# A change to a kernel

A Trainium2 kernel in raw Bass. Each change is traced through the code before it is run; then its result is given, and at the end why.

## The inputs

From the reference program:

~~~python
kernel_name = 'mk_recurrent_d4_jaxref_r8_f28c00'
~~~

The reference program's inputs, by name, type and shape:

~~~text
L0_attn_x: float32 [16, 512, 128]
L0_attn_Wq: float32 [128, 128]
L0_attn_Wk: float32 [128, 128]
L0_attn_Wv: float32 [128, 128]
L0_attn_Wo: float32 [128, 128]
L0_ffn_expert_embeddings: float32 [8, 128]
L0_ffn_first_linear: float32 [8, 256, 128]
L0_ffn_second_linear: float32 [8, 128, 256]
L1_attn_Mq: float32 [128, 512]
L1_attn_Mk: float32 [128, 512]
L1_attn_Mv: float32 [128, 128]
L1_ffn_wqkv: float32 [2, 128, 1536]
L1_ffn_q_scale: float32 [2, 64]
L1_ffn_k_scale: float32 [2, 64]
L1_ffn_wo: float32 [2, 512, 128]
L1_ffn_ln_g: float32 [2, 128]
L1_ffn_ln_b: float32 [2, 128]
L1_ffn_w1: float32 [2, 128, 682]
L1_ffn_b1: float32 [2, 682]
L1_ffn_w2: float32 [2, 341, 128]
L1_ffn_b2: float32 [2, 128]
L2_attn_Wqkv: float32 [384, 128]
L2_attn_bqkv: float32 [384]
L2_attn_Wpre: float32 [16, 16]
L2_attn_Wpost: float32 [16, 16]
L2_attn_Wout: float32 [128, 128]
L2_attn_bout: float32 [128]
L2_ffn_Wg: float32 [8, 128]
L2_ffn_bg: float32 [8]
L2_ffn_W1: float32 [8, 64, 128]
L2_ffn_W2: float32 [8, 128, 64]
L3_attn_W: float32 [128, 384]
L3_ffn_wg_red: float32 [16, 128]
L3_ffn_wg: float32 [8, 16]
L3_ffn_w1: float32 [8, 128, 512]
L3_ffn_b1: float32 [8, 512]
L3_ffn_w2: float32 [8, 512, 128]
L3_ffn_b2: float32 [8, 128]
~~~

## The kernel

This version passes the check below. Parts that the changes do not touch are left out, as marked.

~~~python
import math
from contextlib import ExitStack
import numpy as np
import concourse.bass as bass
from concourse import mybir
F32 = mybir.dt.float32
BF16 = mybir.dt.bfloat16
ALU = mybir.AluOpType
ACT = mybir.ActivationFunctionType
AX = mybir.AxisListType
P = 128
D = 128
T = 512
NC = T // P
# ... lines 15 to 19 left out
class Chain:
    def __init__(self, eng, sem):
        self.eng, self.sem, self.n = eng, sem, 0
    def restart(self):
        self.eng.sem_clear(self.sem)
        self.n = 0
    def __call__(self, ins):
        self.n += 1
        ins.then_inc(self.sem, 1)
        self.eng.wait_ge(self.sem, self.n)
class Rows:
    def __init__(self, nc, ctx, tag, x_dram):
        def sb(name, shape, dt=F32):
            return ctx.enter_context(nc.sbuf_tensor(f"{tag}_{name}", shape, dt))
        def sem(name):
            return nc.alloc_semaphore(f"{tag}_{name}")
        self.nc = nc
        self.x_dram = x_dram.rearrange("b (c p) d -> b p c d", p=P)
# ... lines 38 to 43 left out
        self.xn = sb("xn", [P, NC, D])
        self.xT = sb("xT", [D, T])
# ... lines 46 to 50 left out
        self.xn_ready = sem("xn_ready")
        self.xn_turned = sem("xn_turned")
        self.xT_ready = sem("xT_ready")
    def load(self, sp, b, at):
        sp.wait_ge(self.x_free, b + 1)
        sp.dma_start(self.x[:], self.x_dram[at]).then_inc(self.x_loaded, 16)
    def before_loop(self, dve):
        dve.memset(self.half[:], -0.5).then_inc(self.half_ready, 1)
        dve.memset(self.stats[:], 0.0).then_inc(self.x_free, 1)
    def root(self, pool, b):
        pool.wait_ge(self.half_ready, 1)
        pool.wait_ge(self.var_ready, b + 1)
        pool.tensor_tensor(self.rstd[:], self.var_eps[:], self.half[:], ALU.pow).then_inc(self.rstd_ready, 1)
    def moments_of(self, dve, chain, b):
        dve.wait_ge(self.x_loaded, b * 16 + 16)
        for c in range(NC):
            last = dve.bn_stats(self.stats[:, c, :], self.x[:, c, :])
        chain(last)
        for c in range(NC):
            last = dve.bn_aggr(self.moments[:, c, :], self.stats[:, c, :])
        chain(last)
        dve.tensor_scalar(self.var_eps[:], self.moments[:, :, 1], EPS, None, ALU.add).then_inc(self.var_ready, 1)
    def normalise(self, dve, b):
        dve.wait_ge(self.rstd_ready, b + 1)
        for c in range(NC):
            last = dve.tensor_scalar(self.xn[:, c, :], self.x[:, c, :], self.moments[:, c, 0:1],
                                     self.rstd[:, c:c + 1], ALU.subtract, ALU.mult)
            last.then_inc(self.xn_ready, 1)
        dve.wait_ge(self.xn_ready, b * NC + NC)
        dve.sem_inc(self.x_free, 1)
    def turn(self, pe, bank, ident, b):
        pe.wait_ge(self.xn_ready, b * NC + NC)
        for c in range(NC):
            last = pe.transpose(bank[:, c * P:(c + 1) * P], self.xn[:, c, :], ident[:])
        last.then_inc(self.xn_turned, 1)
# ... lines 86 to 88 left out
def attention_phase(nc, dram, tag, kind, x_dram, s_dram, batches):
    H = 1 if kind == "triu" else 16
    DH = D // H
    U = NC * H
    causal, mixed, triu = kind == "causal", kind == "mixed", kind == "triu"
    with nc.cleanup_on_exit(), ExitStack() as ctx:
        def sb(name, shape, dt=F32):
            return ctx.enter_context(nc.sbuf_tensor(f"{tag}_{name}", shape, dt))
        def sem(name):
            return nc.alloc_semaphore(f"{tag}_{name}")
        def ps(name):
            return ctx.enter_context(nc.psum_tensor(f"{tag}_{name}_ps", [P, 512], F32))
        rows = Rows(nc, ctx, tag, x_dram)
        ident = sb("ident", [P, P])
        n_w = {"causal": 3, "mixed": 5, "triu": 3}[kind]
        w_in = sb("w_in", [D, n_w, D])
        qT, kT = sb("qT", [D, T]), sb("kT", [D, T])
        v = sb("v", [P, NC, H, 32] if causal else [P, NC, D])
        NS = 3 if causal else 2
        probs = sb("probs", [P, NS, T])
        RT = 8 if causal else 2
        probsT = sb("probsT", [P, RT, T])
        neg_max = sb("neg_max", [P, NS])
        row_sum = sb("row_sum", [P, U])
        inv_sum = sb("inv_sum", [P, U])
        o = sb("o", [P, NC, D])
        s_out = sb("s_out", [P, NC, D])
        if not triu:
            w_out = sb("w_out", [D, D])
            oT = sb("oT", [D, T])
# ... lines 119 to 124 left out
        if mixed:
            b_in = sb("b_in", [D, 4])
            b_v = sb("b_v", [P, D])
            b_out = sb("b_out", [P, D])
            cos, sin = sb("cos", [D, T]), sb("sin", [D, T])
            cos_part, sin_part = sb("cos_part", [D, T]), sb("sin_part", [D, T])
            post = sb("post", [P, H, D])
            v_post = sb("v_post", [P, H, NC, D])
# ... lines 133 to 136 left out
        scores_ps = [ps(f"scores{n}") for n in range(NS)]
# ... lines 138 to 142 left out
        weights = sem("weights")
        pads = sem("pads")
        mask_ready = sem("mask_ready")
        projected = sem("projected")
        q_ready, k_ready, v_ready = sem("q_ready"), sem("k_ready"), sem("v_ready")
        v_post_ready = sem("v_post_ready")
        q_head_ready = sem("q_head_ready")
        scores_ready = sem("scores_ready")
        max_ready = sem("max_ready")
        probs_ready = sem("probs_ready")
        probs_turned = sem("probs_turned")
# ... lines 154 to 158 left out
        oT_ready = sem("oT_ready")
        y_ready = sem("y_ready")
        s_ready = sem("s_ready")
        s_stored = sem("s_stored")
        s_free = sem("s_free")
        dve_chain = sem("dve_chain")
        loads = [(ident[:], dram["ident"])]
# ... lines 166 to 177 left out
        SCORE_SCALE = 1.0 / math.sqrt(DH)
        MOMENTS, NORMALISE, TURN = (1, 2, 2) if triu else (U - 24, U - 20, U - 16)
        TURN_BEFORE = (TURN - 8) // H
        NG = U // 4
        s_rows = s_dram.rearrange("b (c p) d -> b p c d", p=P)
        used = (lambda c: (c + 1) * P) if causal else (lambda c: T)
        block = ctx.enter_context(nc.Block())
        @block.sync
        def _(sp):
            for dst, src in loads:
                sp.dma_start(dst, src).then_inc(weights, 16)
            rows.load(sp, 0, 0)
            with sp.Fori(0, batches) as b:
                rows.load(sp, b + 1, (b + 1) % batches)
                sp.wait_ge(s_ready, b + 1)
                sp.dma_start(s_rows[b], s_out[:]).then_inc(s_stored, 16)
                sp.wait_ge(s_stored, b * 16 + 16)
                sp.sem_inc(s_free, 1)
        @block.gpsimd
        def _(pool):
# ... lines 198 to 221 left out
        def _(act):
            def keep_projections(b):
                act.wait_ge(projected, b * 3 + 1)
                act.activation(qT[:], q_ps[:], ACT.Copy,
                               scale=(SCORE_SCALE if triu else 1.0)).then_inc(q_ready, 1)
# ... lines 227 to 239 left out
            with act.Fori(0, batches) as b:
                def exps(u):
                    c, h = divmod(u, H)
                    act.wait_ge(max_ready, b * U + (u + 1))
                    if u >= NS:
                        act.wait_ge(probs_turned, b * U + (u - NS + 1))
                    src = masked[:, u % 2, :] if triu else scores_ps[u % NS][:, 0:used(c)]
                    act.activation(probs[:, u % NS, 0:used(c)], src, ACT.Exp, bias=neg_max[:, u % NS:u % NS + 1],
                                   scale=1.0, accum_out=row_sum[:, u:u + 1]).then_inc(probs_ready, 1)
# ... lines 249 to 271 left out
        def _(dve):
# ... lines 273 to 298 left out
            with dve.Fori(0, batches) as b:
                chain.restart()
                def row_max(u):
# ... lines 302 to 312 left out
                    dve.tensor_reduce(neg_max[:, u % NS:u % NS + 1], src, AX.X, ALU.max,
                                      negate=True).then_inc(max_ready, 1)
# ... lines 315 to 326 left out
                def take_chunk(c):
# ... lines 328 to 330 left out
                    dve.tensor_tensor(o[:, c, :].rearrange("p (h d) -> p h d", h=H),
                                      b_ps[:].rearrange("p (h d) -> p h d", h=H)[:, :, 0:DH],
                                      inv_sum[:, heads].unsqueeze(2).to_broadcast([P, H, DH]),
                                      ALU.mult).then_inc(o_taken, 1)
                def take_unit(u):
# ... lines 336 to 338 left out
                    dst = s_out if triu else o
                    if h == 0:
                        if triu and c == 0:
                            dve.wait_ge(s_free, b + 1)
                        dve.tensor_scalar(dst[:, c, :], out_ps[u % 2][:, 0:D], inv_sum[:, u:u + 1], None,
                                          ALU.mult).then_inc(o_taken, 1)
                    else:
                        dve.wait_ge(o_taken, b * U + u)
                        dve.scalar_tensor_tensor(o[:, c, :], out_ps[u % 2][:, 0:D], inv_sum[:, u:u + 1],
                                                 o[:, c, :], ALU.mult, ALU.add).then_inc(o_taken, 1)
# ... lines 349 to 363 left out
                if mixed:
                    rotate_projections(b + 1)
                    dve.wait_ge(y_ready, b + 1)
                    dve.wait_ge(s_free, b + 1)
                    dve.tensor_tensor(s_out[:], turned_ps[1][:].rearrange("p (c d) -> p c d", c=NC),
                                      b_out[:].unsqueeze(1).to_broadcast([P, NC, D]),
                                      ALU.add).then_inc(s_ready, 1)
                if triu:
                    dve.wait_ge(o_taken, b * U + U)
                    dve.sem_inc(s_ready, 1)
        @block.tensor
        def _(pe):
            pe.wait_ge(weights, 16 * len(loads))
# ... lines 377 to 379 left out
            def project(b):
                pe.wait_ge(rows.xT_ready, b + 1)
                banks = [(0, b_ps), (3, scores_ps[0]), (1, a_ps), (4, scores_ps[1])] if mixed else \
                    [(0, q_ps), (1, k_ps)]
                for n, bank in banks:
                    pe.matmul(bank[:], w_in[:, n, :], rows.xT[:], start=True, stop=True).then_inc(projected, 1)
                for c in range(NC):
                    last = pe.matmul(out_ps[0][:, c * D:(c + 1) * D], rows.xT[:, c * P:(c + 1) * P], w_in[:, 2, :],
                                     start=True, stop=True)
                last.then_inc(projected, 1)
            rows.turn(pe, a_ps, ident, 0)
            project(0)
            with pe.Fori(0, batches) as b:
                pe.wait_ge(k_ready, b + 1)
                if triu:
                    pe.wait_ge(q_ready, b + 1)
                    pe.wait_ge(v_ready, b + 1)
                def scores(u):
# ... lines 398 to 400 left out
                    if u >= NS:
                        pe.wait_ge(probs_ready, b * U + (u - NS + 1))
# ... lines 403 to 406 left out
                    pe.matmul(scores_ps[u % NS][:, 0:used(c)], q, kT[:, 0:used(c)], start=not causal, stop=True,
                              skip_group_check=causal).then_inc(scores_ready, 1)
                def turn_probs(u):
                    c = u // H
                    pe.wait_ge(probs_ready, b * U + (u + 1))
                    if u >= 2:
                        pe.wait_ge(probsT_ready, b * U + (u - 1))
                    for j in range(used(c) // P):
                        last = pe.transpose(turned_ps[u % 2][:, j * P:(j + 1) * P],
                                            probs[:, u % NS, j * P:(j + 1) * P], ident[:])
                    last.then_inc(probs_turned, 1)
                def products(u):
                    c, h = divmod(u, H)
                    pe.wait_ge(probsT_ready, b * U + (u + 1))
                    if u == 0 and mixed:
                        pe.wait_ge(v_ready, b + 1)
                    if u >= 2:
                        pe.wait_ge(o_taken, b * U + (u - 1))
                    if mixed and c == 0:
                        pe.wait_ge(v_post_ready, b * H + (h + 1))
                    dst = out_ps[u % 2][:, 0:D]
# ... lines 428 to 433 left out
                def group_products(n, j):
                    c, four = divmod(n, H // 4)
                    if j == 0:
                        pe.wait_ge(probsT_ready, b * U + (4 * n + 4))
                        if n == 0:
                            pe.wait_ge(v_ready, b + 1)
                        if four == 0 and c >= 2:
                            pe.wait_ge(outT_kept, b * NC + (c - 1))
                    for k in range(4):
                        last = pe.matmul(out_ps[c % 2][32 * k:32 * k + 32, four * P:(four + 1) * P],
                                         v[:, j, 4 * four + k, :],
                                         probsT[:, (4 * n + k) % RT, j * P:(j + 1) * P], start=(j == 0),
# ... lines 446 to 448 left out
                def turn_out(c):
# ... lines 450 to 452 left out
                    if c == TURN_BEFORE:
                        pe.wait_ge(rows.xT_ready, b + 2)
                    for k in range(NC):
                        last = pe.transpose(b_ps[:, k * P:(k + 1) * P], outT[:, k, :], ident[:])
                    last.then_inc(out_turned, 1)
                for i in range(U + (8 if causal else 2)):
                    if i < U:
                        scores(i)
                    if causal:
                        if 2 <= i <= U + 1:
                            turn_probs(i - 2)
                        n, j = divmod(i - 6, 4)
                        if 0 <= n < NG and j <= n // (H // 4):
                            group_products(n, j)
                        if i == U + 5:
                            pe.wait_ge(probs_ready, b * U + U)
                            pe.wait_ge(outT_kept, b * NC + (NC - 1))
                            project(b + 1)
                        if i >= 23 and i % H == 7:
                            turn_out((i - 23) // H)
                    else:
                        if 1 <= i <= U:
                            turn_probs(i - 1)
                        if i >= 2:
                            products(i - 2)
                    if i == TURN:
                        if causal:
                            pe.wait_ge(o_taken, b * NC + TURN_BEFORE)
                        rows.turn(pe, a_ps, ident, b + 1)
                if not causal:
                    pe.wait_ge(o_taken, b * n_taken + (n_taken - 1))
                    project(b + 1)
                pe.wait_ge(o_taken, b * n_taken + n_taken)
                if not triu:
                    for c in range(NC):
                        last = pe.transpose(turned_ps[0][:, c * P:(c + 1) * P], o[:, c, :], ident[:])
                    last.then_inc(o_turned, 1)
                    pe.wait_ge(oT_ready, b + 1)
                    for c in range(NC):
                        last = pe.matmul(turned_ps[1][:, c * D:(c + 1) * D], oT[:, c * P:(c + 1) * P], w_out[:],
# ... lines 493 to 498 stand in the diff
            return ctx.enter_context(nc.sbuf_tensor(f"{tag}_{name}", [P, NC, D], F32))
        def sem(name):
            return nc.alloc_semaphore(f"{tag}_{name}")
        self.x_rows, self.s_rows, self.out_rows = (
            a.rearrange("b (c p) d -> b p c d", p=P) for a in (x_dram, s_dram, out_dram))
        self.x, self.s, self.y, self.e, self.out = sb("gx"), sb("gs"), sb("y"), sb("ge"), sb("gout")
        self.loaded = sem("gate_loaded")
        self.free = sem("gate_free")
        self.neg_abs_ready = sem("neg_abs_ready")
        self.exp_ready = sem("exp_ready")
        self.out_full = sem("out_full")
        self.stored = sem("stored")
        self.out_free = sem("out_free")
    def load(self, sp, b):
        sp.wait_ge(self.free, b + 1)
        sp.dma_start(self.x[:], self.x_rows[b]).then_inc(self.loaded, 16)
        sp.dma_start(self.s[:], self.s_rows[b]).then_inc(self.loaded, 16)
    def exp(self, act, b):
        act.wait_ge(self.neg_abs_ready, b + 1)
        act.activation(self.e[:], self.e[:], ACT.Exp).then_inc(self.exp_ready, 1)
    def finish(self, dve, chain, b):
        self.finish_first(dve, b)
        self.finish_rest(dve, chain, b)
    def finish_first(self, dve, b):
        dve.scalar_tensor_tensor(self.e[:], self.y[:], -1.0, self.y[:], ALU.mult,
                                 ALU.min).then_inc(self.neg_abs_ready, 1)
    def finish_rest(self, dve, chain, b):
        dve.wait_ge(self.loaded, b * 32 + 32)
        chain(dve.tensor_tensor(self.s[:], self.s[:], self.y[:], ALU.mult))
        dve.wait_ge(self.exp_ready, b + 1)
        chain(dve.scalar_tensor_tensor(self.y[:], self.y[:], 0.0, self.e[:], ALU.is_ge, ALU.max))
        dve.tensor_scalar(self.e[:], self.e[:], 1.0, None, ALU.add)
        chain(dve.tensor_tensor(self.s[:], self.s[:], self.y[:], ALU.mult))
        chain(dve.reciprocal(self.e[:], self.e[:]))
        chain(dve.tensor_tensor(self.s[:], self.s[:], self.e[:], ALU.mult))
        dve.wait_ge(self.out_free, b + 1)
        dve.tensor_tensor(self.out[:], self.s[:], self.x[:], ALU.add).then_inc(self.out_full, 1)
        dve.wait_ge(self.out_full, b + 1)
        dve.sem_inc(self.free, 1)
    def before_loop(self, pool):
        pool.sem_inc(self.free, 1)
        pool.sem_inc(self.out_free, 1)
    def store(self, sp, b):
        sp.wait_ge(self.out_full, b + 1)
        sp.dma_start(self.out_rows[b], self.out[:]).then_inc(self.stored, 16)
        sp.wait_ge(self.stored, b * 16 + 16)
        sp.sem_inc(self.out_free, 1)
def experts_phase(nc, dram, tag, kind, x_dram, s_dram, out_dram, batches):
    E = 8
    capacity, lora, top1 = kind == "capacity", kind == "lora", kind == "top1"
    I = {"capacity": 256, "lora": 64, "top1": 512}[kind]
    PAIR = max(1, P // I)
    K = max(1, I // P)
    G = E // PAIR
    CAPACITY = NB * T // E
    GR = 16
    with nc.cleanup_on_exit(), ExitStack() as ctx:
        def sb(name, shape, dt=F32):
            return ctx.enter_context(nc.sbuf_tensor(f"{tag}_{name}", shape, dt))
        def sem(name):
            return nc.alloc_semaphore(f"{tag}_{name}")
        def ps(name):
            return ctx.enter_context(nc.psum_tensor(f"{tag}_{name}_ps", [P, 512], F32))
        rows = Rows(nc, ctx, tag, x_dram)
        gate = Gate(nc, ctx, tag, x_dram, s_dram, out_dram)
        ident = sb("ident", [P, P])
# ... lines 565 to 571 left out
        first = sb("first", [P, NC, E])
# ... lines 573 to 600 left out
        weights = sem("weights")
# ... lines 602 to 612 left out
        dve_chain = sem("dve_chain")
        pre = {"capacity": "L0", "lora": "L2f", "top1": "L3f"}[kind]
        loads = [(ident[:], dram["ident"]), (rank[:], dram["rank"]), (w_gate[:], dram[f"{pre}_w_gate"]),
# ... lines 616 to 621 left out
        TURN = 2
        block = ctx.enter_context(nc.Block())
        @block.sync
        def _(sp):
            for dst, src in loads:
                sp.dma_start(dst, src).then_inc(weights, 16)
            rows.load(sp, 0, 0)
            with sp.Fori(0, batches) as b:
                gate.load(sp, b)
                rows.load(sp, b + 1, (b + 1) % batches)
                gate.store(sp, b)
        @block.gpsimd
        def _(pool):
            gate.before_loop(pool)
            if top1:
                pool.wait_ge(gate_weights, 2)
                pool.tensor_tensor(wg_norm[:], wg_norm[:], wg_half[:], ALU.pow).then_inc(gate_weights, 1)
            rows.root(pool, 0)
            with pool.Fori(0, batches) as b:
                rows.root(pool, b + 1)
        @block.scalar
        def _(act):
            act.wait_ge(weights, 16 * len(loads))
            if top1:
                act.wait_ge(gate_weights, 5)
                act.activation(wg_unitT[:], a_ps[0:GR, 0:E], ACT.Copy).then_inc(gate_weights, 1)
            def keep_next(r):
                act.wait_ge(rows.xn_turned, r + 1)
                act.activation(xT_next[:], a_ps[:], ACT.Copy).then_inc(next_ready, 1)
            def keep_reduced(r):
                act.wait_ge(reduced_done, r + 1)
                act.activation(reducedT[:], gatesT_ps[0:GR, :], ACT.Copy).then_inc(reduced_ready, 1)
            def exp_diff(r):
                act.wait_ge(diff_ready, r + 1)
                act.activation(diff[:], diff[:], ACT.Exp).then_inc(weight_ready, 1)
# ... lines 657 to 661 left out
            with act.Fori(0, batches) as b:
                for g in range(G):
                    if g >= 2:
                        act.wait_ge(y_done, b * E + (g - 1) * PAIR)
                    for k in range(K):
                        n = g * K + k
                        act.wait_ge(hidden_done, b * G * K + (n + 1))
                        bias = b1[:, n:n + 1] if top1 else 0.0
                        act.activation(hidden[:, g % 2, k, :], hidden_ps[n % 2][:], act_fn,
                                       bias=bias).then_inc(hidden_ready, 1)
# ... lines 672 to 679 left out
        def _(dve):
# ... lines 681 to 785 left out
        def _(pe):
# ... lines 787 to 859 left out
def grouped_attention_phase(nc, dram, tag, x_dram, s_dram, batches):
    G, S, W = 8, 8, 64
    R2 = S // 2
    U = R2 * G
# ... lines 864 to 866 left out
        def sb(name, shape, dt=F32):
            return ctx.enter_context(nc.sbuf_tensor(f"{tag}_{name}", shape, dt))
        def sem(name):
            return nc.alloc_semaphore(f"{tag}_{name}")
        def ps(name):
            return ctx.enter_context(nc.psum_tensor(f"{tag}_{name}_ps", [P, 512], F32))
        rows = Rows(nc, ctx, tag, x_dram)
        ident = sb("ident", [P, P])
        wq, wk, wv = sb("wq", [D, S * W]), sb("wk", [D, S, 2, W]), sb("wv", [D, D])
        qT = sb("qT", [P, G, S, T // G])
        kT = sb("kT", [P, G, S, T // G])
        xT_twice = sb("xT_twice", [D, G, 2, T // G])
        v = sb("v", [P, R2, G, 32])
        probs = sb("probs", [P, 2, G, S, T // G])
        neg_max = sb("neg_max", [P, 3])
        col_sum = sb("col_sum", [P, U])
        inv_sum = sb("inv_sum", [P, U])
        outT = sb("outT", [P, 2, T])
        s_out = sb("s_out", [P, NC, D])
        scores_ps = [ps("scores0"), ps("scores1"), ps("scores2")]
# ... lines 887 to 889 left out
        weights = sem("weights")
        pads = sem("pads")
        projected = sem("projected")
        q_kept, k_kept = sem("q_kept"), sem("k_kept")
        twice_ready = sem("twice_ready")
        v_projected, v_ready = sem("v_projected"), sem("v_ready")
        scores_ready, max_ready, probs_ready = sem("scores_ready"), sem("max_ready"), sem("probs_ready")
# ... lines 897 to 899 left out
        s_free, s_stored = sem("s_free"), sem("s_stored")
        dve_chain = sem("dve_chain")
        loads = [(ident[:], dram["ident"]), (wq[:], dram["L1_Mq"]), (wv[:], dram["L1_Mv"])]
        loads += [(wk[:, :, twice, :], dram["L1_Mk"].rearrange("d (s w) -> d s w", s=S)) for twice in range(2)]
        MOMENTS, NORMALISE, TURN = 8, 12, 14
        s_rows = s_dram.rearrange("b (c p) d -> b p c d", p=P)
# ... lines 906 to 908 left out
        block = ctx.enter_context(nc.Block())
        @block.sync
        def _(sp):
            for dst, src in loads:
                sp.dma_start(dst, src).then_inc(weights, 16)
            rows.load(sp, 0, 0)
            with sp.Fori(0, batches) as b:
                rows.load(sp, b + 1, (b + 1) % batches)
                sp.wait_ge(o_taken, b * 2 + 4)
                sp.dma_start(s_rows[b], s_out[:]).then_inc(s_stored, 16)
                sp.wait_ge(s_stored, b * 16 + 16)
                sp.sem_inc(s_free, 1)
        @block.gpsimd
        def _(pool):
            pool.sem_inc(s_free, 1)
            rows.root(pool, 0)
            with pool.Fori(0, batches) as b:
                rows.root(pool, b + 1)
# ... lines 927 to 978 left out
                def keep_v():
                    dve.wait_ge(v_projected, b + 1)
                    for half in range(2):
                        for n in range(2):
                            lo = half * 64
                            src = v_ps[n][lo:lo + 64, :].rearrange("p (g r two d) -> p r g two d", g=4, r=R2, two=2)
                            dve.tensor_copy(v[lo:lo + 64, :, n * 4:n * 4 + 4, 0:DV],
                                            src[:, :, :, half, :]).then_inc(v_ready, 1)
# ... lines 987 to 1044 left out
                def scores(u):
                    r, g = divmod(u, G)
                    if u >= 3:
                        pe.wait_ge(probs_ready, b * U + (u - 2))
                    pe.matmul(scores_ps[u % 3][:], kT[:, g, 2 * r:2 * r + 2, :].rearrange("p a t -> p (a t)"),
                              qT[:, g, :, :].rearrange("p s t -> p (s t)"), start=True,
                              stop=True).then_inc(scores_ready, 1)
                def project_v():
                    pe.wait_ge(o_taken, b * 2 + 2)
                    for g in range(G):
                        last = pe.matmul(v_ps[g // 4][:, (g % 4) * D:(g % 4 + 1) * D],
                                         xT_twice[:, g, :, :].rearrange("p a t -> p (a t)"), wv[:],
                                         start=True, stop=True)
                    last.then_inc(v_projected, 1)
# ... lines 1059 to 1090 left out
def local_transformer_phase(nc, dram, tag, x_dram, s_dram, out_dram, batches):
    L, H, W = 2, 8, 64
    HP = H // 2
    HID = 341
# ... lines 1095 to 1097 left out
    KEYS = P + W
    with nc.cleanup_on_exit(), ExitStack() as ctx:
        def sb(name, shape, dt=F32):
            return ctx.enter_context(nc.sbuf_tensor(f"{tag}_{name}", shape, dt))
        def sem(name):
            return nc.alloc_semaphore(f"{tag}_{name}")
        def ps(name):
            return ctx.enter_context(nc.psum_tensor(f"{tag}_{name}_ps", [P, 512], F32))
        rows = Rows(nc, ctx, tag, x_dram)
        gate = Gate(nc, ctx, tag, x_dram, s_dram, out_dram)
        x = gate.y
        ident, ident16 = sb("ident", [P, P]), sb("ident16", [P, P], BF16)
        band16, band = sb("band16", [P, KEYS], BF16), sb("band", [P, KEYS])
        rotary = sb("rotary", [P, 4, NC, W])
        scale = sb("scale", [P, 2, L, W])
# ... lines 1113 to 1125 left out
        cos_part, sin_part = sb("cos_part", [P, 2, T]), sb("sin_part", [P, 2, T])
        turned_rows = sb("turned_rows", [P, 2, T])
        qT, kT = sb("qT", [P, 2, HP, T]), sb("kT", [P, HP, T])
        v = sb("v", [P, NC, H * W])
        probs = sb("probs", [P, 3, 2, 2 * P])
        probsT = sb("probsT", [P, 2, 4 * P])
        row_max, neg_max = sb("row_max", [P, 3, 2]), sb("neg_max", [P, 3, 2])
        row_sum, inv_sum = sb("row_sum", [P, NC * H]), sb("inv_sum", [P, NC * H])
        neg_one = sb("neg_one", [P, 2])
        oT = sb("oT", [P, 2, 4, P])
# ... lines 1136 to 1139 left out
        mixed = sb("mixed", [P, 3, T])
# ... lines 1141 to 1145 left out
        weights = sem("weights")
# ... lines 1147 to 1154 left out
        scores_ready, max_ready, probs_ready = sem("scores_ready"), sem("max_ready"), sem("probs_ready")
        probs_scaled = sem("probs_scaled")
        probs_turned, probsT_ready, out_ready = sem("probs_turned"), sem("probsT_ready"), sem("out_ready")
        oT_ready = sem("oT_ready")
# ... lines 1159 to 1164 left out
        dve_chain, pool_chain = sem("dve_chain"), sem("pool_chain")
        loads = [(ident[:], dram["ident"]), (band[:], dram["band"]),
                 (rotary[:], dram["L1_rotary"]), (scale[:, 0], dram["L1_q_scale"].partition_broadcast(P)),
                 (scale[:, 1], dram["L1_k_scale"].partition_broadcast(P)),
                 (b2[:], dram["L1_b2"].partition_broadcast(P))]
# ... lines 1170 to 1180 left out
        block = ctx.enter_context(nc.Block())
        @block.sync
        def _(sp):
            for dst, src in loads:
                sp.dma_start(dst, src).then_inc(weights, 16)
            rows.load(sp, 0, 0)
            with sp.Fori(0, batches) as b:
                gate.load(sp, b)
                rows.load(sp, b + 1, (b + 1) % batches)
                gate.store(sp, b)
# ... lines 1191 to 1300 left out
                    def keep_oT(c):
                        act.wait_ge(out_ready, b * L * N_PAIR + (l * N_PAIR + (c + 1) * HP))
                        if c >= 2:
                            act.wait_ge(wo_done, b * L * NC + (l * NC + c - 1))
                        act.activation(oT[:, c % 2].rearrange("p k t -> p (k t)"), o_ps[c % 2][:],
                                       ACT.Copy).then_inc(oT_ready, 1)
# ... lines 1307 to 1326 left out
        def _(dve):
# ... lines 1328 to 1452 left out
        def _(pe):
            pe.wait_ge(weights, 16 * len(loads))
            pe.wait_ge(tables, 2)
            def turn(src):
                for c in range(NC):
                    last = pe.transpose(a_ps[:, c * P:(c + 1) * P], src[:, c, :], ident[:])
                return last
# ... lines 1460 to 1464 left out
            def project(b, l, j):
# ... lines 1466 to 1492 left out
            def up(b, l, k):
                m, ring = HK[k], up_banks[l]
                for j in (2 * k, 2 * k + 1):
# ... lines 1496 to 1498 left out
                    first = (j % 2) * HID + k * P
# ... lines 1500 to 1513 left out
            with pe.Fori(0, batches) as b:
                for l in range(L):
                    if l:
                        pe.wait_ge(x_ready, b * (2 * L - 1) + 2 * l)
                        turn(x).then_inc(x_turned, 1)
# ... lines 1519 to 1523 left out
                    def scores(i):
                        c, hp = divmod(i, HP)
                        lo = 0 if c else W
                        if i >= 3:
                            pe.wait_ge(probs_ready, b * L * N_PAIR + (l * N_PAIR + i - 2))
                        for hh in range(2):
                            dst = score_banks[i % 3][:, hh * KEYS + lo:(hh + 1) * KEYS]
# ... lines 1531 to 1533 left out
                        last.then_inc(scores_ready, 1)
                    def turn_probs(i):
                        c = i // HP
                        pe.wait_ge(probs_scaled, b * L * N_PAIR + (l * N_PAIR + i + 1))
# ... lines 1538 to 1545 left out
                        last.then_inc(probs_turned, 1)
                    def products(i):
                        c, hp = divmod(i, HP)
                        pe.wait_ge(probsT_ready, b * L * N_PAIR + (l * N_PAIR + i + 1))
                        if hp == 0 and c >= 2:
                            pe.wait_ge(oT_ready, b * L * NC + (l * NC + c - 1))
# ... lines 1552 to 1559 left out
                    def project_o(c):
                        pe.wait_ge(oT_ready, b * L * NC + (l * NC + c + 1))
# ... lines 1562 to 1575 left out
                    turn(x).then_inc(x_turned, 1)
# ... lines 1577 to 1586 left out
                    turn(hn).then_inc(hn_turned, 1)
# ... lines 1588 to 1603 left out
def constants():
# ... lines 1605 to 1615 left out
    root = 8.0 ** -0.25
# ... lines 1617 to 1628 left out
    tabs = [np.cos(fr) * sc * 8.0, np.sin(fr) * sc * sign * 8.0, np.cos(fr) / sc, np.sin(fr) / sc * sign]
    out["L1_rotary"] = np.stack(tabs).reshape(4, NC, P, 64).transpose(2, 0, 1, 3).astype(np.float32).copy()
    return out
def layouts(a):
# ... lines 1633 to 1648 left out
    w, bias = a["L2_attn_Wqkv"], a["L2_attn_bqkv"]
    out["L2_w_in"] = np.stack([w[0:128].T, w[128:256].T, w[256:384].T, w[0:128][swap].T, w[128:256][swap].T], axis=1)
    out["L2_b_in"] = np.stack([bias[0:128], bias[0:128][swap], bias[128:256], bias[128:256][swap]], axis=1)
    out["L2_b_v"] = bias[256:384]
    out["L2_pre"] = np.repeat(a["L2_attn_Wpre"].T, 8, axis=0)
    out["L2_post"] = np.repeat(a["L2_attn_Wpost"].T, 8, axis=1)
    out["L2_WoutT"] = a["L2_attn_Wout"].T
    out["L2_attn_bout"] = a["L2_attn_bout"]
# ... lines 1657 to 1666 left out
    out["L3f_w1"] = a["L3_ffn_w1"].transpose(1, 0, 2).reshape(128, 32, 128)
    out["L3f_w2"] = a["L3_ffn_w2"].reshape(32, 128, 128).transpose(1, 0, 2)
    out["L3f_b1"] = a["L3_ffn_b1"].reshape(32, 128).T
    out["L3_ffn_b2"] = a["L3_ffn_b2"]
    return out
def program(nc, dram, x_in, x_out, layers, batches):
    scratch = [nc.dram_tensor(f"x_after_{n}", (batches, T, D), F32, kind="Internal").ap() for n in layers[:-1]]
    xs = [x_in] + scratch + [x_out]
    s = nc.dram_tensor("attention_out", (batches, T, D), F32, kind="Internal").ap()
    for n, layer in enumerate(layers):
        src, dst = xs[n], xs[n + 1]
        if layer == 0:
            attention_phase(nc, dram, "a0", "causal", src, s, batches)
            experts_phase(nc, dram, "f0", "capacity", src, s, dst, batches)
        elif layer == 1:
# ... lines 1682 to 1688 stand in the diff
            experts_phase(nc, dram, "f3", "top1", src, s, dst, batches)
def build(nc, inputs, layers, batches):
    arrays, dram = {}, {}
    host = {**constants(), **layouts(inputs), "x": inputs["L0_attn_x"]}
    for name, a in host.items():
        arrays[f"in_{name}"] = np.ascontiguousarray(a)
        dram[name] = nc.dram_tensor(f"in_{name}", a.shape, mybir.dt.from_np(a.dtype), kind="ExternalInput").ap()
    out = nc.dram_tensor("out", (batches, T, D), F32, kind="ExternalOutput").ap()
    program(nc, dram, dram["x"], out, layers, batches)
    return arrays
def kernel(**inputs):
    import concourse.bacc as bacc
    from concourse.bass_utils import run_bass_kernel_spmd
    nc = bacc.Bacc("TRN2", target_bir_lowering=False, num_devices=1)
# ... lines 1703 to 1706 left out
~~~

## The check

Each version is built for the chip and then run in the instruction-level simulator with its race detector on. The run must end, and the outputs must be finite and agree with the reference within bounds. A version can fail by a data race, a semaphore race, a deadlock, NaN or inf, wrong values, a read of memory that it has not written, or a refusal by the build. The simulator fills memory that was never written with NaN and refuses most reads of bytes that still belong to an earlier tile. The race detector takes semaphore waits and drains, with what follows from them, as order. Queue order serves between TensorE's matmuls and transposes, except in the row-tile case below; on another engine it does not order a compute instruction's write after an earlier compute instruction's read, whatever the distance. It also counts as data races, when nothing orders them, two engines on one PSUM bank and 32-partition quadrant, reads included; two matmuls from different row tiles of one tiling mode into one bank and quadrant; and two Pool instructions in which different Q7 cores both read or both write the same 16 partitions, the cores being counted from each operand's start partition. A wait on an engine's compute instruction covers its earlier compute instructions. Most reads of SBUF or PSUM bytes last written under another tensor's name are refused, padding included.

## Change 1, to the kernel above

~~~diff
--- before.py
+++ after.py
@@ -493,6 +493,345 @@
                                          start=True, stop=True)
                     last.then_inc(y_ready, 1)
                     pe.wait_ge(s_ready, b + 1)
+def mixed_attention_phase(nc, dram, tag, x_dram, s_dram, batches):
+    H, B32, NQ = 16, 32, 4
+    NI = T // B32
+    NG = H // NQ
+    U = NG * NI
+    DH = D // H
+    PV_LAG = 20
+    NS, NPR, NT = 4, 4, 2
+    with nc.cleanup_on_exit(), ExitStack() as ctx:
+        def sb(name, shape, dt=F32):
+            return ctx.enter_context(nc.sbuf_tensor(f"{tag}_{name}", shape, dt))
+        def sem(name):
+            return nc.alloc_semaphore(f"{tag}_{name}")
+        def ps(name):
+            return ctx.enter_context(nc.psum_tensor(f"{tag}_{name}_ps", [P, 512], F32))
+        rows = Rows(nc, ctx, tag, x_dram)
+        ident = sb("ident", [P, P])
+        w_in, w_out = sb("w_in", [D, 5, D]), sb("w_out", [D, D])
+        pre = sb("pre", [D, H])
+        post = sb("post", [P, NG, D])
+        b_in, b_v, b_out = sb("b_in", [D, 4]), sb("b_v", [P, D]), sb("b_out", [P, D])
+        cos, sin = sb("cos", [D, T]), sb("sin", [D, T])
+        cos_part, sin_part = sb("cos_part", [D, T]), sb("sin_part", [D, T])
+        qT, kT = sb("qT", [D, T]), sb("kT", [D, T])
+        q_mixed = sb("q_mixed", [D, 2, NI, NQ, B32])
+        x_copies = sb("x_copies", [D, NI, NQ, B32])
+        v = sb("v", [P, NI, D])
+        v_post = sb("v_post", [P, NG, NI, D])
+        probs = sb("probs", [P, NPR, T])
+        probsT = sb("probsT", [P, NT, NI, T])
+        neg_max = sb("neg_max", [P, NS])
+        row_sum = sb("row_sum", [P, U])
+        inv_sum = sb("inv_sum", [P, U])
+        oT = sb("oT", [D, T])
+        s_out = sb("s_out", [P, NC, D])
+        scores_ps = [ps(f"scores{n}") for n in range(NS)]
+        acc_ps = ps("acc")
+        p_ps = [ps("p0"), ps("p1"), ps("p2")]
+        weights = sem("weights")
+        projected = sem("projected")
+        q_ready, k_parts, k_ready = sem("q_ready"), sem("k_parts"), sem("k_ready")
+        copies_ready = sem("copies_ready")
+        v_projected, v_ready = sem("v_projected"), sem("v_ready")
+        q_mixed_ready, v_post_ready = sem("q_mixed_ready"), sem("v_post_ready")
+        scores_ready, max_ready, probs_ready = sem("scores_ready"), sem("max_ready"), sem("probs_ready")
+        inv_ready, probs_scaled, probs_turned = sem("inv_ready"), sem("probs_scaled"), sem("probs_turned")
+        products_done = sem("products_done")
+        oT_ready, y_ready, s_ready = sem("oT_ready"), sem("y_ready"), sem("s_ready")
+        s_stored, s_free = sem("s_stored"), sem("s_free")
+        dve_chain = sem("dve_chain")
+        loads = [(ident[:], dram["ident"]), (w_in[:], dram["L2_w_in"]), (w_out[:], dram["L2_WoutT"]),
+                 (pre[:], dram["L2_pre"]), (b_in[:], dram["L2_b_in"]),
+                 (b_v[:], dram["L2_b_v"].partition_broadcast(P)),
+                 (b_out[:], dram["L2_attn_bout"].partition_broadcast(P)),
+                 (cos[:], dram["L2_cos"]), (sin[:], dram["L2_sin"])]
+        post_by_quadrant = dram["L2_post"].rearrange("(g a) d -> a g d", a=NQ)
+        loads += [(post[a * B32:(a + 1) * B32], post_by_quadrant[a].partition_broadcast(B32)) for a in range(NQ)]
+        s_rows = s_dram.rearrange("b (c p) d -> b p c d", p=P)
+        MOMENTS, NORMALISE, TURN = 24, 29, 32
+        PROJECT_Q, ROTATE_Q, PROJECT_K, ROTATE_K, PROJECT_V = 35, 38, 40, 42, 44
+        block = ctx.enter_context(nc.Block())
+        @block.sync
+        def _(sp):
+            for dst, src in loads:
+                sp.dma_start(dst, src).then_inc(weights, 16)
+            rows.load(sp, 0, 0)
+            def store(b):
+                sp.wait_ge(s_ready, b + 2)
+                sp.dma_start(s_rows[b], s_out[:]).then_inc(s_stored, 16)
+                sp.wait_ge(s_stored, b * 16 + 16)
+                sp.sem_inc(s_free, 1)
+            with sp.Fori(0, batches - 1) as b:
+                rows.load(sp, b + 1, b + 1)
+                store(b)
+            store(batches - 1)
+        @block.gpsimd
+        def _(pool):
+            pool.sem_inc(s_free, 1)
+            pool.wait_ge(weights, 16 * len(loads))
+            def mix_q(b, g):
+                if g == 0:
+                    pool.wait_ge(q_ready, b + 1)
+                pool.wait_ge(scores_ready, b * U + (g - 1) * NI)
+                for a in range(NQ):
+                    h = g * NQ + a
+                    pool.tensor_tensor(q_mixed[:, g % 2, :, a, :], qT[:].rearrange("f (i q) -> f i q", i=NI),
+                                       pre[:, h:h + 1].unsqueeze(2).to_broadcast([D, NI, B32]),
+                                       ALU.mult).then_inc(q_mixed_ready, 1)
+            def mix_v(b, g):
+                if g == 0:
+                    pool.wait_ge(v_ready, b * 4 + 4)
+                pool.wait_ge(products_done, b * U + (g + 1 - NG) * NI)
+                pool.tensor_tensor(v_post[:, g], v[:], post[:, g:g + 1, :].to_broadcast([P, NI, D]),
+                                   ALU.mult).then_inc(v_post_ready, 1)
+            def mix_q_first(g):
+                if g == 0:
+                    pool.wait_ge(q_ready, 1)
+                for a in range(NQ):
+                    h = g * NQ + a
+                    pool.tensor_tensor(q_mixed[:, g % 2, :, a, :], qT[:].rearrange("f (i q) -> f i q", i=NI),
+                                       pre[:, h:h + 1].unsqueeze(2).to_broadcast([D, NI, B32]),
+                                       ALU.mult).then_inc(q_mixed_ready, 1)
+            def mix_v_first(g):
+                if g == 0:
+                    pool.wait_ge(v_ready, 4)
+                pool.tensor_tensor(v_post[:, g], v[:], post[:, g:g + 1, :].to_broadcast([P, NI, D]),
+                                   ALU.mult).then_inc(v_post_ready, 1)
+            rows.root(pool, 0)
+            mix_q_first(0)
+            mix_q_first(1)
+            for g in range(NG):
+                mix_v_first(g)
+            def body(b, last):
+                mix_q(b, 2)
+                if not last:
+                    rows.root(pool, b + 1)
+                mix_q(b, 3)
+                if not last:
+                    mix_q(b + 1, 0)
+                    mix_v(b + 1, 0)
+                    mix_q(b + 1, 1)
+                    for g in range(1, NG):
+                        mix_v(b + 1, g)
+            with pool.Fori(0, batches - 1) as b:
+                body(b, False)
+            body(batches - 1, True)
+        @block.scalar
+        def _(act):
+            def exps(b, n):
+                act.wait_ge(max_ready, b * U + (n + 1))
+                if n >= NPR:
+                    act.wait_ge(probs_turned, b * U + (n - NPR + 1))
+                act.activation(probs[:, n % NPR, :], scores_ps[n % NS][:], ACT.Exp, bias=neg_max[:, n % NS:n % NS + 1],
+                               scale=1.0, accum_out=row_sum[:, n:n + 1]).then_inc(probs_ready, 1)
+            def scale_probs(b, n):
+                act.wait_ge(inv_ready, b * U + (n + 1))
+                act.activation(probs[:, n % NPR, :], probs[:, n % NPR, :], ACT.Copy,
+                               scale=inv_sum[:, n:n + 1]).then_inc(probs_scaled, 1)
+            def copies(b):
+                act.wait_ge(rows.xn_turned, b + 1)
+                act.activation(rows.xT[:], p_ps[2][:], ACT.Copy).then_inc(rows.xT_ready, 1)
+                act.activation(x_copies[:], p_ps[2][:].rearrange("d (i q) -> d i q", i=NI).unsqueeze(2)
+                               .to_broadcast([D, NI, NQ, B32]), ACT.Copy).then_inc(copies_ready, 1)
+            def keep_oT(b):
+                act.wait_ge(products_done, b * U + U)
+                act.activation(oT[:], acc_ps[:], ACT.Copy).then_inc(oT_ready, 1)
+            def step(b, n):
+                if n < U:
+                    exps(b, n)
+                if n >= 1:
+                    scale_probs(b, n - 1)
+            act.sem_inc(oT_ready, 1)
+            copies(0)
+            for n in range(PV_LAG):
+                step(0, n)
+            def body(b, last):
+                for n in range(PV_LAG, U + 1):
+                    step(b, n)
+                    if n == TURN + 1 and not last:
+                        copies(b + 1)
+                if not last:
+                    for n in range(PV_LAG):
+                        step(b + 1, n)
+                keep_oT(b)
+            with act.Fori(0, batches - 1) as b:
+                body(b, False)
+            body(batches - 1, True)
+        @block.vector
+        def _(dve):
+            chain = Chain(dve, dve_chain)
+            rows.before_loop(dve)
+            dve.sem_inc(s_ready, 1)
+            dve.wait_ge(weights, 16 * len(loads))
+            def rotate_parts(b, n):
+                plain, swapped = p_ps[0], p_ps[1]
+                dve.wait_ge(projected, b * 4 + 2 * n + 1)
+                dve.scalar_tensor_tensor(cos_part[:], plain[:], b_in[:, 2 * n:2 * n + 1], cos[:], ALU.add, ALU.mult)
+                dve.wait_ge(projected, b * 4 + 2 * n + 2)
+                chain(dve.scalar_tensor_tensor(sin_part[:], swapped[:], b_in[:, 2 * n + 1:2 * n + 2],
+                                               sin[:], ALU.add, ALU.mult))
+            def rotate_q(b, first=False):
+                rotate_parts(b, 0)
+                if not first:
+                    dve.wait_ge(q_mixed_ready, b * H)
+                chain(dve.tensor_tensor(qT[:], cos_part[:], sin_part[:], ALU.add))
+                dve.sem_inc(q_ready, 1)
+            def rotate_k(b):
+                rotate_parts(b, 1)
+                dve.sem_inc(k_parts, 1)
+            def finish_k():
+                dve.tensor_tensor(kT[:], cos_part[:], sin_part[:], ALU.add).then_inc(k_ready, 1)
+            def keep_v(b, m):
+                dve.wait_ge(v_projected, b * 4 + (m + 1))
+                dve.tensor_tensor(v[:, 4 * m:4 * m + 4, :], p_ps[m % 3][:].rearrange("p (i d) -> p i d", i=4),
+                                  b_v[:].unsqueeze(1).to_broadcast([P, 4, D]), ALU.add).then_inc(v_ready, 1)
+            def row_max(b, n):
+                dve.wait_ge(scores_ready, b * U + (n + 1))
+                if n >= NS:
+                    dve.wait_ge(probs_ready, b * U + (n - NS + 1))
+                dve.tensor_reduce(neg_max[:, n % NS:n % NS + 1], scores_ps[n % NS][:], AX.X, ALU.max,
+                                  negate=True).then_inc(max_ready, 1)
+            def invert(b, n):
+                dve.wait_ge(probs_ready, b * U + (n + 1))
+                dve.reciprocal(inv_sum[:, n:n + 1], row_sum[:, n:n + 1]).then_inc(inv_ready, 1)
+            def turn_probs(b, n):
+                g, i = divmod(n, NI)
+                dve.wait_ge(probs_scaled, b * U + (n + 1))
+                dve.transpose(probsT[:, g % NT, :, i * B32:(i + 1) * B32],
+                              probs[:, n % NPR, :].rearrange("p (i q) -> p i q", i=NI)).then_inc(probs_turned, 1)
+            def free_probsT(b, g):
+                dve.wait_ge(products_done, b * U + (g - NT + 1) * NI)
+            def keep_y(b):
+                dve.wait_ge(y_ready, b + 1)
+                dve.wait_ge(s_free, b + 1)
+                dve.tensor_tensor(s_out[:], p_ps[2][:].rearrange("p (c d) -> p c d", c=NC),
+                                  b_out[:].unsqueeze(1).to_broadcast([P, NC, D]), ALU.add).then_inc(s_ready, 1)
+            def step(b, n, first=False):
+                if n < U:
+                    row_max(b, n)
+                if 1 <= n <= U:
+                    invert(b, n - 1)
+                if n >= 2:
+                    if (n - 2) % NI == 0 and not (first and n - 2 < NT * NI):
+                        free_probsT(b, (n - 2) // NI)
+                    turn_probs(b, n - 2)
+            rows.moments_of(dve, chain, 0)
+            rows.normalise(dve, 0)
+            rotate_q(0, True)
+            rotate_k(0)
+            finish_k()
+            for m in range(4):
+                keep_v(0, m)
+            for n in range(PV_LAG):
+                step(0, n, True)
+            def body(b, last):
+                chain.restart()
+                for n in range(PV_LAG, U + 2):
+                    step(b, n)
+                    if not last:
+                        if n == MOMENTS:
+                            rows.moments_of(dve, chain, b + 1)
+                        if n == NORMALISE:
+                            rows.normalise(dve, b + 1)
+                        if n == ROTATE_Q:
+                            rotate_q(b + 1)
+                        if n == ROTATE_K:
+                            rotate_k(b + 1)
+                        if n >= PROJECT_V + 2 and n < PROJECT_V + 6:
+                            keep_v(b + 1, n - PROJECT_V - 2)
+                        if n == U - 1:
+                            finish_k()
+                if not last:
+                    for n in range(PV_LAG):
+                        step(b + 1, n)
+                keep_y(b)
+            with dve.Fori(0, batches - 1) as b:
+                body(b, False)
+            body(batches - 1, True)
+        @block.tensor
+        def _(pe):
+            pe.wait_ge(weights, 16 * len(loads))
+            def turn(b):
+                pe.wait_ge(rows.xn_ready, b * NC + NC)
+                for c in range(NC):
+                    last = pe.transpose(p_ps[2][:, c * P:(c + 1) * P], rows.xn[:, c, :], ident[:])
+                last.then_inc(rows.xn_turned, 1)
+            def project(b, n):
+                pe.wait_ge(rows.xT_ready, b + 1)
+                if n:
+                    pe.wait_ge(q_ready, b + 1)
+                for m, w in enumerate(((0, 3), (1, 4))[n]):
+                    pe.matmul(p_ps[m][:], w_in[:, w, :], rows.xT[:], start=True, stop=True).then_inc(projected, 1)
+            def project_v(b, m):
+                if m == 0:
+                    pe.wait_ge(copies_ready, b + 1)
+                    pe.wait_ge(k_parts, b + 1)
+                if m == 3:
+                    pe.wait_ge(v_ready, b * 4 + 1)
+                for j in range(4):
+                    i = 4 * m + j
+                    last = pe.matmul(p_ps[m % 3][:, j * D:(j + 1) * D], x_copies[:, i].rearrange("d a q -> d (a q)"),
+                                     w_in[:, 2, :], start=True, stop=True)
+                last.then_inc(v_projected, 1)
+            def scores(b, n):
+                g, i = divmod(n, NI)
+                if n == 0:
+                    pe.wait_ge(k_ready, b + 1)
+                if i == 0:
+                    pe.wait_ge(q_mixed_ready, b * H + (g + 1) * NQ)
+                if n >= NS:
+                    pe.wait_ge(probs_ready, b * U + (n - NS + 1))
+                pe.matmul(scores_ps[n % NS][:], q_mixed[:, g % 2, i].rearrange("f a q -> f (a q)"), kT[:],
+                          start=True, stop=True).then_inc(scores_ready, 1)
+            def products(b, p):
+                g, i = divmod(p, NI)
+                if i == 0:
+                    pe.wait_ge(probs_turned, b * U + (g + 1) * NI)
+                    pe.wait_ge(v_post_ready, b * NG + (g + 1))
+                if p == 0:
+                    pe.wait_ge(oT_ready, b + 1)
+                pe.matmul(acc_ps[:], v_post[:, g, i, :], probsT[:, g % NT, i, :], start=(p == 0),
+                          stop=(p == U - 1)).then_inc(products_done, 1)
+            def finish(b, last):
+                pe.wait_ge(oT_ready, b + 2)
+                if not last:
+                    pe.wait_ge(v_ready, b * 4 + 8)
+                for c in range(NC):
+                    last = pe.matmul(p_ps[2][:, c * D:(c + 1) * D], oT[:, c * P:(c + 1) * P], w_out[:],
+                                     start=True, stop=True)
+                last.then_inc(y_ready, 1)
+            turn(0)
+            project(0, 0)
+            project(0, 1)
+            for m in range(4):
+                project_v(0, m)
+            for n in range(PV_LAG):
+                scores(0, n)
+            def body(b, last):
+                for n in range(PV_LAG, U):
+                    scores(b, n)
+                    products(b, n - PV_LAG)
+                    if not last:
+                        if n == TURN:
+                            pe.wait_ge(s_ready, b + 1)
+                            turn(b + 1)
+                        if n == PROJECT_Q:
+                            project(b + 1, 0)
+                        if n == PROJECT_K:
+                            project(b + 1, 1)
+                        if PROJECT_V <= n < PROJECT_V + 4:
+                            project_v(b + 1, n - PROJECT_V)
+                for n in range(PV_LAG):
+                    if not last:
+                        scores(b + 1, n)
+                    products(b, n + U - PV_LAG)
+                finish(b, last)
+            with pe.Fori(0, batches - 1) as b:
+                body(b, False)
+            body(batches - 1, True)
 class Gate:
     def __init__(self, nc, ctx, tag, x_dram, s_dram, out_dram):
         def sb(name):
@@ -1682,7 +2021,7 @@
             grouped_attention_phase(nc, dram, "a1", src, s, batches)
             local_transformer_phase(nc, dram, "f1", src, s, dst, batches)
         elif layer == 2:
-            attention_phase(nc, dram, "a2", "mixed", src, s, batches)
+            mixed_attention_phase(nc, dram, "a2", src, s, batches)
             experts_phase(nc, dram, "f2", "lora", src, s, dst, batches)
         else:
             attention_phase(nc, dram, "a3", "triu", src, s, batches)
~~~

### Trace

1. Hunks.
 - Hunk 1 adds `mixed_attention_phase`. New SBUF: `q_mixed` (2 slots), `x_copies`, `v_post`, `probs` (4 slots), `probsT` (2 slots) and others. PSUM: `scores_ps` x4, `acc_ps`, `p_ps` x3. It brings about 20 semaphores and programs for all five engines, with each batch's first 20 steps issued in the previous body's tail.
 - Hunk 2 makes layer 2 call it.
 - Constants: NI = 16, NG = 4, U = 64, NS = NPR = 4, NT = 2.

2. Space and legality.
 - PSUM: 4 + 1 + 3 = 8 banks, each [P, 512] fp32, exactly full.
 - SBUF per partition: `probsT` 64 KiB, `v_post` 32, `q_mixed` 16, and 8 each for `x_copies`, `v` and `probs`. The rest is some 30, well under 208.
 - Pool touches only SBUF, and every Pool operand starts at partition 0, so its cores never cross. `dve.transpose` works on 32x32 blocks, which suits [128, 16, 32] on both sides.
 - Nothing is refused here.

3. Do the input rows race across batches?
 - `load(b+1)` waits `x_free` b+2, raised after `normalise(b)` has waited for its own writes.
 - `normalise(b+1)` overwrites `xn` at n = 29. DVE has already passed `projected` for b, and PE issued those matmuls after `turn(b)`.
 - `turn(b+1)` writes `p_ps[2]` after `s_ready` b+1, hence after `keep_y(b-1)`. For b = 0 that value is only the initial increment. The earlier reader `keep_v(0,2)` is instead covered by `scores(0,4)`'s wait on `probs_ready`, because exp 0 waits a `max_ready` that DVE gives after `keep_v`. Closed.

4. Are the projections safe in `p_ps`?
 - `project(.,1)` waits `q_ready`, so the q banks have been read.
 - `project_v` m = 0 waits `copies_ready` and `k_parts`, freeing all three banks. m = 3 reuses bank 0 after `pe.wait_ge(v_ready, b * 4 + 1)`.
 - `finish` waits `v_ready` b*4+8 before it takes bank 2.
 - `cos_part`: `rotate_q(b+1)` writes it after `finish_k`'s read. The wait on `projected` covers that, since PE waited `k_ready` for `scores(b,0)` earlier.

5. Does Pool overwrite live operands?
 - `mix_q(b,2)` waits `scores_ready` b*64+16, so group 0 has left slot 0. `mix_q(b+1,0)` waits b*64+48 and `mix_q(b+1,1)` waits b*64+64. All are right.
 - `mix_v(b+1,g)` waits products b*64+(g+1)*16, which is right.
 - `keep_v(b+1)` overwrites `v`, which `mix_v(b,3)` reads. DVE waited `q_mixed_ready` (b+1)*16 in `rotate_q` at n = 38, and that last `mix_q` follows `mix_v(b,3)` on Pool. The wait covers it.

6. Do `probs` and `probsT` recycle properly?
 - `exps(b,n)` for n >= 4 waits `probs_turned` n-3. For `exps(b+1,0..3)` that wait is absent, yet `max_ready` comes from `row_max(b+1,n)`, which DVE issues after `turn_probs(b,63)` in step 65. Covered.
 - `free_probsT` for group 0 of b+1 waits products b*64+48, for group 1 b*64+64; each is the previous use of that slot.
 - `neg_max`: `row_max(b+1,0..3)` follows `invert(b,63)`, which waited `probs_ready` b*64+64. Covered.

7. Does `scores_ps` recycle properly over the batch edge?
 - `scores(b,n)` has `if n >= NS: pe.wait_ge(probs_ready, b * U + (n - NS + 1))`. In the middle, n = 40 waits for 37, so exp 36 has left bank 0.
 - In the tail, `scores(b+1,0..3)` write banks 0..3 with no such wait. Their previous readers are `row_max` and `exps` of n = 60, 61, 62 and 63 of batch b.
 - What remains is `pe.wait_ge(k_ready, b + 1)`, called with b+1, on n = 0. That increment comes from `finish_k()`, issued `if n == U - 1`, right after DVE's `step(b, 63)`.
 - That step holds `row_max(63)` (`scores_ready` 64, `probs_ready` 60), `invert(62)` (`probs_ready` 63) and `turn_probs(61)` (`probs_scaled` 62).
 - So `k_ready` carries exp 62 and everything before it on ScalarE. Banks 0, 1 and 2 are free, and so is DVE's read of bank 3.
 - `exps(b,63)` reads `scores_ps[3]` and raises `probs_ready` to 64. Only DVE's `invert(63)`, in step 64 after `finish_k`, waits for that.

8. Can another PE wait before `scores(b+1,3)` carry exp 63?
 - The tail runs `scores(b+1,0)`, `products(b,44)`, `scores(b+1,1)`, `products(b,45)`, `scores(b+1,2)`, `products(b,46)`, `scores(b+1,3)`.
 - `products` waits only where i == 0, and 44, 45 and 46 have i = 12, 13, 14. The next such wait is `products(b,48)`, one trip after the suspect matmul.
 - `scores(b+1,0)` also waits `q_mixed_ready` (b+1)*16+4. Pool's `mix_q(b+1,0)` waits `q_ready` (n = 38) and `scores_ready` b*64+48, neither of which includes exp 63. Pool's `root` waits on `var_ready`, from n = 24.
 - Within the body, `scores(b,63)` waited `probs_ready` 60. The `project_v` waits at n = 44..47 reach no later than `keep_v(b+1,0)` at DVE step 46.
 - No printed wait orders the matmul into bank 3 behind ScalarE's read. The PSUM page of the Trainium skill says that TensorE writing and ScalarE reading one bank and quadrant at once is a collision, and that the hardware does not arbitrate.

9. Might a deadlock come before it?
 - DVE step 18 of b+1 waits products b*64+64. PE gives that after `scores(b+1,19)`, which needs exp 15 and so `probs_turned` 12. That is already available.
 - `products(b,48)` needs `turn_probs(b,63)`, done before DVE's tail begins.
 - `mix_q(b+1,1)` needs all scores of b, and PE first needs it at n = 16 of the tail.
 - `keep_oT(b)` follows ACT's tail, and `finish` waits for it. No cycle appears.
 - `s_free` has two incrementers, but SP's first increment depends on `keep_y(0)`, which needs Pool's. No semaphore race.

10. Weighing. The accumulator `acc_ps` is guarded by `oT_ready`, and the layouts look consistent. The one fault found is the missing order at the batch edge. It is first met in batch 0's tail, where `scores(1,3)` writes `scores_ps[3]` while `exps(0,63)` may still be reading it. The order is absent on every schedule, so a detector that follows semaphores should report it. The forecast is a data race.

Verdict before the run: it fails with a data race (chance of passing: 13 in 100).

### Result

The version failed with a data race.

~~~text
PsumBankConflict: PSUM bank conflict (core 0): PE WRITE(a2_scores3_ps) and the earlier Activation READ(a2_scores3_ps) both use PSUM bank 3, partitions 0-31, and nothing orders them: the earlier instruction is Activation instruction #4461 and engine PE is only synchronized with Activation instructions through #4460.
Prior Instruction I-7349 : ACT Activation wait:S[a2_probs_turned]>=R[Activation_tmp_7317] out=[dt.float32@a2_probs_set+1536:[[2048, 128], [1, 512]], dt.float32@a2_row_sum_set+63:[[64, 128], [1, 1]]] in=[dt.float32@a2_scores3_ps_set:[[512, 128], [1, 512]], dt.float32@a2_neg_max_set+3:[[4, 128], [1, 1]], 1, 0] func=ActivationFunctionType.Exp  update:S[a2_probs_ready]++1
Current Instruction I-9261 :  PE Matmult out=[dt.float32@a2_scores3_ps_set:[[512, 128], [1, 512]]] in=[dt.float32@a2_kT_set:[[512, 128], [1, 512]], dt.float32@a2_q_mixed_set+384:[[4096, 128], [1, 128]]] start_tensor_calc=True stop_tensor_calc=True tile_size=(128, 128) tile_position=(0, 0)  update:S[a2_scores_ready]++1
~~~

## Trying a fix

Steps 7 and 8 found this: PE's I-9261 is `scores(b + 1, 3)`, ACT's I-7349 (#4461) is exp 63 on `a2_scores3_ps`, and PE is synchronized only through #4460, exp 62. The tail can supply the missing `probs_ready` wait per reused bank; the prologue's first four matmuls need none.

~~~diff
--- before.py
+++ after.py
@@ -827,4 +827,6 @@
                 for n in range(PV_LAG):
                     if not last:
+                        if n < NS:
+                            pe.wait_ge(probs_ready, b * U + (U + n - NS + 1))
                         scores(b + 1, n)
                     products(b, n + U - PV_LAG)
~~~

For n = 0 to 3 the tail now waits for `probs_ready` b*64+61 to b*64+64, so exps 60 to 63 have left their banks. Exp 63 needs only `row_max(63)` and `probs_turned` b*64+60, both given without PE's tail, so no cycle arises. No memory is added and the count stays positive. Steps 3 to 6 show no second race; wrong values, or a race hidden by this one, remain the risk. Chance of passing: 85 in 100.

The patched version passed the check.

The pass confirms that the race is gone in the simulator; the patched version was not run on a chip. The patch cures the fault: `scores(b + 1, 3)` now follows exp 63, giving up their overlap and holding back the `products` queued behind. For n = 0 to 2 the waits repeat order that `k_ready` already gave. In the cause, "#4460, exp 62" is false: `scale_probs(b, 61)` stands between exps 62 and 63 on ScalarE.

## Why change 1 failed

A reused PSUM bank needs order after its last reader, even when that reader belongs to the previous batch; the rule comes from the check and the PSUM page. Before the change, `attention_phase` had it through `turn_probs(U - 1)`, which waits for `probs_ready` b*U+U. The page says the chip does not arbitrate and colliding reads mostly return wrong data, so results on a chip could be wrong if the two overlap; not run.

The trace in hindsight. The forecast of a data race was right. Step 7 decided it, and step 8 excluded the other PE waits. The message prints no batch, so step 10's "batch 0's tail" follows from the code alone.

One slip: step 1 has "each batch's first 20 steps issued in the previous body's tail", but batch 0's are issued before the loop, where the first four `scores` write score banks that this phase has not yet used.

The patched version's pass settles, for the simulator, step 9's deadlock doubt with the added waits in place. It shows no second fault.

To carry over. When a software pipeline moves a batch's first steps into the previous batch's tail, recheck every guard such as `if n >= NS` that skips a wait for first uses: the ring slot now has a reader in the previous batch. Work out how far the remaining waits reach on that reader's engine, instruction by instruction.
